# A change to a kernel

A Trainium2 kernel in raw Bass. Each change is traced through the code before it is run; then its result is given, and at the end why.

## The inputs

From the reference program:

~~~python
kernel_name = 'mk_lm_tower_d1_tok_ids4096_r4_5703ee'
_drawn_inputs = setup_inputs
def setup_inputs(seed: int=0):
    np.random.seed(seed)
    _w = jnp.asarray
    def _rec_inputs():
        import jax
        import jax.numpy as jnp
        _rk = jax.random.key(seed)
        x = jax.random.randint(jax.random.fold_in(_rk, 1), (4, 512), 0, 50399, jnp.int32)
        return x
    x = _rec_inputs()
    def _L0_tok_setup():
        import jax, jax.numpy as jnp
        import numpy as np
        SHARDS = 8
        VOCAB = 12600
        VS = VOCAB // SHARDS
        D = 1024
        SEQ = 512
        B = 4
        key = jax.random.key(seed)
        k1, k2, k3 = jax.random.split(key, 3)
        x = jax.random.randint(k1, (B, SEQ), 0, VOCAB, dtype=jnp.int32)
        kernel = jax.random.normal(k2, (SHARDS, VS, D), jnp.float32) * (1.0 / np.sqrt(VOCAB))
        bias = jnp.zeros((D,), jnp.float32)
        pos_emb = jax.random.normal(k3, (SEQ, D), jnp.float32) * 0.02
        return {'x': x, 'kernel': kernel, 'bias': bias, 'pos_emb': pos_emb}
    _L0_tok_all = _L0_tok_setup()
    _L0_tok_in = {k: v for k, v in _L0_tok_all.items() if k in ('kernel', 'bias', 'pos_emb')}
    del _L0_tok_all
    def _L0_attn_setup():
        import jax, jax.numpy as jnp
        import numpy as np
        B, S, EMB = (2, 512, 1024)
        NHEADS, KVHEADS, HEAD_D = (32, 8, 128)
        SPLITS = (NHEADS * HEAD_D, KVHEADS * HEAD_D, KVHEADS * HEAD_D)
        key = jax.random.key(seed)
        k1, k2, k3 = jax.random.split(key, 3)
        q = jax.random.normal(k1, (B, S, EMB), dtype=jnp.float32)
        w_qkv = jax.random.normal(k2, (sum(SPLITS), EMB), dtype=jnp.float32) * 0.02
        w_dense = jax.random.normal(k3, (EMB, NHEADS * HEAD_D), dtype=jnp.float32) * 0.02
        return {'q': q, 'w_qkv': w_qkv, 'w_dense': w_dense}
    _L0_attn_all = _L0_attn_setup()
    _L0_attn_in = {k: v for k, v in _L0_attn_all.items() if k in ('w_qkv', 'w_dense')}
    del _L0_attn_all
    def _L0_ffn_setup():
        import jax, jax.numpy as jnp
        import numpy as np
        B, L, H, Dh, M = (4, 512, 16, 64, 256)
        D = H * Dh
        key = jax.random.key(seed)
        kx, ku, kd, kp = jax.random.split(key, 4)
        x = jax.random.normal(kx, (B, L, D), dtype=jnp.float32)
        up = jax.random.normal(ku, (H, Dh, M), dtype=jnp.float32)
        down = jax.random.normal(kd, (H, M, Dh), dtype=jnp.float32)
        perm = jax.random.permutation(kp, D)
        return {'x': x, 'up': up, 'down': down, 'perm': perm}
    _L0_ffn_all = _L0_ffn_setup()
    _L0_ffn_in = {k: v for k, v in _L0_ffn_all.items() if k in ('up', 'down', 'perm')}
    del _L0_ffn_all
    return {'x': x, 'L0_tok_kernel': _L0_tok_in['kernel'], 'L0_tok_bias': _L0_tok_in['bias'], 'L0_tok_pos_emb': _L0_tok_in['pos_emb'], 'L0_attn_w_qkv': _L0_attn_in['w_qkv'], 'L0_attn_w_dense': _L0_attn_in['w_dense'], 'L0_ffn_up': _L0_ffn_in['up'], 'L0_ffn_down': _L0_ffn_in['down'], 'L0_ffn_perm': _L0_ffn_in['perm']}
def setup_inputs(seed=0):
    import zlib
    import numpy as np
    out = dict(_drawn_inputs(seed))
    spreads = {'L0_tok_bias': (0.0, 0.1)}
    factors = {'L0_tok_pos_emb': 3.367}
    for name, (base, spread) in spreads.items():
        noise = np.random.default_rng([zlib.crc32(name.encode()), seed]).standard_normal(out[name].shape)
        drawn = base * np.exp(spread * noise) if base else spread * noise
        out[name] = jnp.asarray(drawn.astype(out[name].dtype))
    for name, factor in factors.items():
        out[name] = (out[name] * factor).astype(out[name].dtype)
    return out
~~~

## The kernel

This version passes the check below. Parts that the changes do not touch are left out, as marked.

~~~python
from collections import namedtuple
from contextlib import ExitStack
import concourse.bass as bass
from concourse import mybir
F32 = mybir.dt.float32
F32R = mybir.dt.float32r
BF16 = mybir.dt.bfloat16
I32 = mybir.dt.int32
U32 = mybir.dt.uint32
ALU = mybir.AluOpType
ACT = mybir.ActivationFunctionType
P = 128
B, S, E = 4, 512, 1024
G, HQ, D = 8, 4, 128
KT = E // P
TT = S // P
SHARDS, VS = 8, 1575
VOCAB = SHARDS * VS
HEADS, DH, MH = 16, 64, 256
PAIRS = HEADS // 2
EDGE = 2 * (SHARDS - 1) + 1
SCALE = float(D) ** -0.5
EPS = 1e-5
LOWEST = -3.0e38
RAW, RW = 4, 11
P_OFF = [0, 128, 384, 768]
P_LEN = 1280
SC_AT = [(0, 0), (0, 256), (1, 0), (2, 0)]
PT_OFF = [0, 512, 896]
PT_LEN = 1152
Step = namedtuple("Step", "kind b g i")
FIRST = ("S0 N0 Q2 H0 H1 Ta0 H2 Tb0 S1 Q3 H3 N1 H4 H5 Ta1 H6 Tb1 S2 H7 Q0 N2 PV0 Ta2 Tb2 S3 PV1 K N3 Q1 Ta3 "
         "PV2 Tb3 V PV3 VT")
MID = ("S0 N0 Q2 D0 Ta0 D1 Tb0 S1 N1 Q3 D2 Ta1 D3 Tb1 S2 D4 D5 N2 D6 D7 PV0 Ta2 Q0 Tb2 S3 PV1 K N3 Q1 Ta3 "
       "PV2 Tb3 V PV3 VT")
STATS = ("S0 N0 Q2 D0 Ta0 D1 Tb0 S1 N1 Q3 D2 Ta1 D3 Tb1 S2 D4 D5 N2 D6 D7 Z0 PV0 Z1 Ta2 Z2 Q0 Z3 Tb2 S3 Z4 PV1 K "
# ... lines 37 to 39 left out
MLP = ("S0 N0 Q2 q D0 Ta0 f D1 Tb0 S1 N1 Q3 D2 Ta1 D3 Tb1 S2 p F D4 D5 N2 D6 r D7 u0 PV0 u1 "
       "Ta2 u2 Q0 u3 Tb2 S3 P PV1 o N3 K R Ta3 U0 PV2 U1 Tb3 U2 Q1 U3 V PV3 VT")
GATHER = ("S0 N0 Q2 q A D0 Ta0 D1 Tb0 S1 N1 Q3 G0 D2 Ta1 D3 Tb1 S2 G1 D4 D5 N2 D6 G2 D7 PV0 Ta2 Q0 Tb2 S3 PV1 G3 K N3 Q1 "
          "Ta3 PV2 Tb3 V PV3 VT")
EMBED = ("S0 N0 Q2 D0 B0 Ta0 D1 B1 Tb0 S1 N1 Q3 D2 B2 Ta1 D3 B3 Tb1 S2 D4 D5 N2 D6 D7 B4 PV0 B5 Ta2 Q0 B6 Tb2 S3 B7 "
         "PV1 K N3 Q1 Ta3 PV2 Tb3 V PV3 VT")
TURN = ("S0 N0 Q2 D0 Ta0 La D1 Tb0 S1 N1 Lb Q3 X0 Ta1 D2 X1 Tb1 S2 D3 D4 N2 X2 D5 X3 D6 X4 D7 X5 PV0 X6 Ta2 X7 Tb2 S3 "
        "PV1 Q0 N3 K Q1 Ta3 PV2 Tb3 V PV3 VT")
LAST = ("S0 N0 Q2 D0 Ta0 D1 Tb0 S1 N1 Q3 W D2 D3 Ta1 D4 Tb1 S2 D5 D6 N2 D7 PV0 Ta2 Tb2 S3 PV1 PV2 N3 Ta3 Tb3 PV3")
START = "A G0 G1 G2 G3 B0 B1 B2 B3 B4 B5 B6 B7 La Lb X0 X1 X2 X3 X4 X5 X6 X7 Q0 K Q1 V VT"
REST = "D0 D1 D2 D3 D4 Z0 Z1 D5 Z2 Z3 D6 D7 Z4 Z5 Z6 Z7 Y0 Y1"
def unit(order, b, g):
    n = 8 * b + g
    out = []
    for t in order.split():
        kind = t.rstrip("0123456789")
        i = int(t[len(kind):] or 0)
        pair = 2 * (g - 1)
        if kind in ("S", "N", "Ta", "Tb", "PV") or t in ("Q2", "Q3"):
            out.append(Step(kind, b, g, i))
        elif kind in ("Q", "K", "V", "VT"):
            out.append(Step(kind, (n + 1) // 8, (n + 1) % 8, i))
        elif kind == "D":
            out.append(Step(kind, (n - 1) // 8, (n - 1) % 8, i))
        elif kind == "H":
            out.append(Step(kind, b, 0, i))
        elif kind in ("A", "G", "B", "La", "Lb", "X"):
            out.append(Step(kind, b + 1, 0, i))
        elif kind in ("Z", "Y"):
            out.append(Step(kind, b - 1, 0, i))
        elif kind == "W":
            out.append(Step(kind, b, 0, 0))
        elif kind in ("f", "p", "r", "o"):
            out.append(Step(kind.upper(), b - 1, 0, pair))
        elif kind in ("F", "P", "R"):
            out.append(Step(kind, b - 1, 0, pair + 1))
        elif kind == "q":
            if pair > 0 and b > 0:
                out.append(Step("O", b - 1, 0, pair - 1))
        elif kind == "u":
            out.append(Step("U", b - 1, 0, 4 * pair + i))
        elif kind == "U":
            out.append(Step("U", b - 1, 0, 4 * (pair + 1) + i))
    return out
# ... lines 84 to 103 left out
STEPS = schedule()
JOBS = ("Q", "K", "V", "D", "H", "Z", "Y", "B", "X", "U", "O", "end U", "end O")
class Tally:
    def __init__(self):
        jobs = [s for s in STEPS if s.kind in JOBS]
        self.at = {s: n for n, s in enumerate(STEPS)}
        self.job = {s: n for n, s in enumerate(jobs)}
        self.qk = {s: n for n, s in enumerate(s for s in jobs if s.kind in ("Q", "K"))}
        self.tiles, self.tile, user = [], {}, []
# ... lines 113 to 130 left out
            self.tiles += own
            user += [s] * len(own)
        self.user, self.splits, place = user, {s: [] for s in STEPS}, 0
        for m in range(RW, len(self.tiles)):
            place = max(place, self.at[user[m - RW]])
            self.splits[STEPS[place]].append(m)
def tower_kernel(nc, x_cols, x_row, table, bias, pos, edge_cols, w_qkv, w_dense, w_up, w_down, perm_cols, out):
    scratch = nc.dram_tensor("h1_rows", [E, S], F32).ap()
    weights = {"qkv": w_qkv, "dense": w_dense, "up": w_up, "down": w_down}
    tally = Tally()
    job, splits, tiles = tally.job, tally.splits, tally.tiles
    NT = len(tiles)
    def bank(s):
        return job[s] % 2
    def full(s):
        return job[s] + 1
    def before(s):
        return job[s] // 2
    def head(s):
        return 4 * (8 * s.b + s.g) + s.i
    def turn_a(s):
        return 9 * (8 * s.b + s.g) + {"VT": 0, "Ta": 1 + 2 * s.i, "Tb": 2 + 2 * s.i}[s.kind]
    def turn_b(s):
        return 5 * (8 * s.b + s.g) + {"VT": 0, "Ta": 1 + s.i}[s.kind]
    ctx = ExitStack()
    with ctx:
        def sb(name, shape, dt, at=ctx):
            return at.enter_context(nc.sbuf_tensor(name, shape, dt))
        def ps(name, shape, dt=F32):
            return ctx.enter_context(nc.psum_tensor(name, shape, dt))
        def sem(name):
            return ctx.enter_context(nc.semaphore(name))
# ... lines 163 to 167 left out
        hacc = sb("hacc", [P, KT, S], F32)
# ... lines 169 to 186 left out
        prob = sb("prob", [P, P_LEN], F32)
# ... lines 188 to 196 left out
        ones = sb("ones", [P, P], F32)
        edges = sb("edges", [96, E], BF16)
        coef = sb("coef", [96, B * S], BF16)
        edge_consts = sb("edge_consts", [96, 3], F32)
        xi = sb("xi", [P, B * TT], I32)
        rows = sb("rows", [P, B * TT], I32)
        perm = sb("perm", [P, KT], I32)
        perm_out = sb("perm_out", [P, B, KT], I32)
        stats = sb("stats", [P, TT, 2, 6], F32)
        moments = sb("moments", [P, TT, 2], F32)
        var_eps = sb("var_eps", [P, TT], F32)
        inv_var = sb("inv_var", [P, TT], F32)
        rstd = sb("rstd", [P, TT], F32)
        shift = sb("shift", [P, TT], F32)
# ... lines 211 to 220 left out
            h_tok = sb("h_tok", [P, TT, E], F32, own)
            row_buf = sb("row_buf", [P, E], F32, own)
# ... lines 223 to 229 left out
        pv = ps("pv", [P, S])
        fb = ps("fb", [P, 2, S])
        const_in = sem("const_in")
        edge_in = sem("edge_in")
        edge_step = sem("edge_step")
        rows_ready = sem("rows_ready")
        zeroed = sem("zeroed")
        selected = sem("selected")
        pos_in = sem("pos_in")
        gathered = sem("gathered")
        h_step = sem("h_step")
        rstd_done = sem("rstd_done")
        row_ready = sem("row_ready")
        job_full = sem("job_full")
# ... lines 244 to 247 left out
        w_ready = sem("w_ready")
# ... lines 249 to 278 left out
        apart = sem("apart")
        end_weights = sem("end_weights")
        end_turned = [sem(f"end_turned{p}") for p in range(PAIRS)]
        end_centred = sem("end_centred")
        end_scaled = sem("end_scaled")
        def free(s):
            return bank_free[bank(s)], job[s] // 2 + 1
        block = ctx.enter_context(nc.Block())
        @block.sync
        def _(sp):
            def load(m):
                name, index = tiles[m]
                sp.dma_start(w_raw[:, m % RAW, :], weights[name][index]).then_inc(w_in[m % RAW], 16)
            sp.dma_start(xi[:, :], x_cols).then_inc(const_in, 16)
            sp.dma_start(perm[:, :], perm_cols).then_inc(const_in, 16)
            for part in range(3):
                at = slice(32 * part, 32 * part + 32)
                sp.dma_start(edge_consts[at, :], edge_cols).then_inc(const_in, 16)
                sp.dma_start(hacc[at, 0:4, :].rearrange("p a n -> p (a n)").bitcast(I32),
                             x_row.partition_broadcast(32)).then_inc(const_in, 16)
            for c in range(TT):
                sp.dma_start(h_tok[:, c, :], pos[c * P:(c + 1) * P, :]).then_inc(pos_in, 16)
            sp.wait_ge(zeroed, 1)
            shards = table.rearrange("(s v) e -> s v e", v=VS)
            n = SHARDS - 1
            for part in range(3):
                at = 32 * part
                sp.dma_start(row_buf[at:at + n, :], shards[0:n, VS - 1, :]).then_inc(edge_in, 16)
                sp.dma_start(row_buf[at + n:at + 2 * n, :], shards[1:SHARDS, 0, :]).then_inc(edge_in, 16)
                sp.dma_start(row_buf[at + 2 * n:at + EDGE, :], bias).then_inc(edge_in, 16)
            for m in range(RAW):
                load(m)
            for m in range(RW):
                sp.wait_ge(w_ready, m + 1)
                load(m + RAW)
            for s in STEPS:
                if s.kind == "A" and s.b > 0:
                    sp.wait_ge(job_full, full(Step("O", s.b - 2, 0, PAIRS - 1) if s.b > 1 else Step("H", 0, 0, 7)))
                    for c in range(TT):
                        sp.dma_start(h_tok[:, c, :], pos[c * P:(c + 1) * P, :]).then_inc(pos_in, 16)
                if s.kind == "D" and s.g == G - 1:
                    if s.i == 0 and s.b > 0:
                        sp.wait_ge(turned[0], 64 * s.b)
                        sp.wait_ge(turned[1], 64 * s.b)
                    sp.wait_ge(*free(s))
                    sp.dma_start(scratch[s.i * P:(s.i + 1) * P, :], hacc[:, s.i, :]).then_inc(stored, 16)
                if s.kind == "W":
                    sp.wait_ge(job_full, full(Step("Q", s.b, G - 1, HQ - 1)))
                    for p in range(PAIRS):
                        sp.dma_start(end_up[:, p, :], w_up[p]).then_inc(end_weights, 16)
                        sp.dma_start(end_down[:, p, :], w_down[p]).then_inc(end_weights, 16)
                for m in splits[s]:
                    if m + RAW < NT:
                        sp.wait_ge(w_ready, m + 1)
                        load(m + RAW)
        @block.tensor
        def _(pe):
            def product(dst, a_hi, a_lo, b_hi, b_lo, first, last):
                pe.matmul(dst, a_hi, b_hi, start=first, stop=False)
                pe.matmul(dst, a_hi, b_lo, start=False, stop=False)
                return pe.matmul(dst, a_lo, b_hi, start=False, stop=last)
# ... lines 340 to 353 left out
            def turn(at, c, t, j):
                return pe.transpose(tp[:, at, c:c + P], prob[:, P_OFF[t] + j * P:P_OFF[t] + (j + 1) * P], ident[:, :])
# ... lines 356 to 369 left out
            def start_job(s):
                if before(s) > 0:
                    pe.wait_ge(bank_free[bank(s)], before(s))
                return fb[:, bank(s), :]
            def four(dst, blocks):
                for j in range(4):
                    mm = pe.transpose(dst[:, j * P:(j + 1) * P], blocks(j), ident[:, :])
                mm.then_inc(job_full, 1)
            pe.wait_ge(zeroed, 4)
            pe.wait_ge(selected, 2)
            for s in STEPS:
# ... lines 381 to 437 left out
                elif s.kind == "Z":
                    half, c = s.i // 4, s.i % 4
                    if c == 0:
                        pe.wait_ge(*free(Step("D", s.b, G - 1, 4 * half + 3)))
                    four(start_job(s), lambda j: hacc[:, 4 * half + j, c * P:(c + 1) * P])
                elif s.kind == "Y":
                    pe.wait_ge(root_diag if s.i else mean_diag, s.b + 1)
                    dst = start_job(s)
                    pe.matmul(dst, ones[:, :], hp[:, 0, :] if s.i else y_raw[:, :], start=True, stop=True)\
                        .then_inc(job_full, 1)
                elif s.kind == "B":
                    c, half = s.i // 2, s.i % 2
                    if s.i == 0:
                        pe.wait_ge(edge_step, 9)
                    dst = start_job(s)
                    pe.matmul(dst, coef[:, s.b * S + c * P:s.b * S + (c + 1) * P], edges[:, half * S:(half + 1) * S],
                              start=True, stop=True).then_inc(job_full, 1)
                elif s.kind == "X":
                    c, half = s.i // 2, s.i % 2
                    if half == 0:
                        pe.wait_ge(row_ready, 4 * s.b + (c + 1))
                    four(start_job(s), lambda j: row_buf[:, (4 * half + j) * P:(4 * half + j + 1) * P])
                elif s.kind == "U":
                    p, w = s.i // 4, s.i % 4
                    m = tally.tile[s]
                    if w == 0:
                        pe.wait_ge(y_ready, PAIRS * s.b + p + 1)
                        pe.wait_ge(w_ready, m + 1)
                    dst = start_job(s)
                    cols = slice(w * P, (w + 1) * P)
                    product(dst, w_hi[:, m % RW, cols], w_lo[:, m % RW, cols], y_hi[:, :], y_lo[:, :], True, True)\
                        .then_inc(job_full, 1)
                elif s.kind == "end U":
                    p, w = s.i // 4, s.i % 4
# ... lines 472 to 484 left out
                elif s.kind == "O":
# ... lines 486 to 488 left out
                    for w in range(4):
# ... lines 490 to 492 left out
                        mm = product(dst, w_hi[:, m % RW, cols], w_lo[:, m % RW, cols], g_hi[:, w, :], g_lo[:, w, :],
                                     w == 0, w == 3)
                    mm.then_inc(job_full, 1)
        @block.scalar
        def _(act):
            copy = ACT.Copy
            def split(m):
                act.wait_ge(w_in[m % RAW], 16 * (m // RAW + 1))
                act.activation(w_hi[:, m % RW, :], w_raw[:, m % RAW, :], copy).then_inc(w_rounded, 1)
            def normalise_tokens(b, c):
                if c > 0:
                    act.wait_ge(job_full, full(Step("X", b, 0, 2 * c - 1)))
                act.activation(row_buf[:, :], h_tok[:, c, :], ACT.Identity,
                               scale=rstd[:, c:c + 1], bias=shift[:, c:c + 1]).then_inc(row_ready, 1)
            for m in range(RW):
                split(m)
            for s in STEPS:
                if s.kind == "S":
                    act.wait_ge(max_ready, head(s) + 1)
# ... lines 512 to 552 left out
                elif s.kind == "Y":
                    act.wait_ge(job_full, full(s))
                    act.activation((rstd2 if s.i else mean2)[:, :], fb[:, bank(s), :], copy)\
                       .then_inc(bank_free[bank(s)], 1)
                elif s.kind == "Z" and s.i == 7:
                    act.wait_ge(stat_step, 6 * s.b + 6)
                    act.activation(root2[:, :], inv_var2[:, :], ACT.Sqrt).then_inc(root_done, 1)
                elif s.kind == "La":
                    act.wait_ge(h_step, 15 * s.b + 14)
                    act.activation(rstd[:, :], inv_var[:, :], ACT.Sqrt).then_inc(rstd_done, 1)
                elif s.kind == "Lb":
                    act.wait_ge(h_step, 15 * s.b + 15)
                    normalise_tokens(s.b, 0)
                elif s.kind == "X":
                    c, half = s.i // 2, s.i % 2
                    act.wait_ge(job_full, full(s))
                    act.activation(xn_hi[:, 4 * half:4 * half + 4, c * P:(c + 1) * P],
                                   fb[:, bank(s), :].rearrange("p (j t) -> p j t", j=4), copy).then_inc(x_hi, 1)
                    if half == 1 and c + 1 < TT:
                        normalise_tokens(s.b, c + 1)
                elif s.kind == "P":
                    n = PAIRS * s.b + s.i
                    act.wait_ge(scaled, n + 1)
                    if n > 0:
                        act.wait_ge(job_full, full(Step("U", (n - 1) // PAIRS, 0, 4 * ((n - 1) % PAIRS) + 3)))
                    act.activation(y_hi[:, :], y_raw[:, :], copy).then_inc(y_rounded, 1)
                elif s.kind == "U":
                    p, w = s.i // 4, s.i % 4
                    n = 2 * (PAIRS * s.b + p)
                    act.wait_ge(job_full, full(s))
                    if n > 0 or w > 1:
                        act.wait_ge(g_low_dve if w % 2 else g_low_pool, n + w // 2)
# ... lines 585 to 589 left out
                elif s.kind == "end U":
                    p, w = s.i // 4, s.i % 4
                    if p > 1 and w == 0:
                        act.wait_ge(job_full, full(Step("end O", s.b, 0, p - 2)))
                    act.wait_ge(job_full, full(s))
                    act.activation(end_g[:, s.i % PAIRS, :], fb[:, bank(s), :], ACT.Gelu)\
                       .then_inc(bank_free[bank(s)], 1)
                for m in splits[s]:
                    act.wait_ge(job_full, full(tally.user[m - RW]))
                    split(m)
        @block.vector
        def _(dve):
            dve.memset(row_buf[:, :], 0.0).then_inc(zeroed, 1)
            for t, value in ((mask[:, :], 0.0), (ident[:, :], 0.0), (ones[:, :], 1.0)):
                dve.memset(t, value).then_inc(zeroed, 1)
            dve.memset(pt3_hi[:, :, :].bitcast(F32), 0.0).then_inc(zeroed, 1)
            dve.memset(pt3_lo[:, :, :].bitcast(F32), 0.0).then_inc(pv_free, 1)
            dve.wait_ge(const_in, 128)
            dve.tensor_scalar(rows[:, :], xi[:, :], 0, VOCAB - 1, ALU.max, ALU.min).then_inc(rows_ready, 1)
            steps = [0]
            def step(ins):
                ins.then_inc(edge_step, 1)
                steps[0] += 1
                dve.wait_ge(edge_step, steps[0])
            dve.wait_ge(edge_in, 144)
            edge_rows = row_buf[0:96, :]
            step(dve.tensor_scalar(edge_rows, edge_rows, edge_consts[:, 2:3], None, ALU.mult))
            step(dve.tensor_copy(edges[:, :], edge_rows))
            step(dve.tensor_tensor(edge_rows, edge_rows, edges[:, :], ALU.subtract))
            step(dve.tensor_copy(edges[32:64, :], row_buf[32:64, :]))
            step(dve.tensor_copy(edges[64:96, :], row_buf[64:96, :]))
            step(dve.tensor_tensor(row_buf[64:96, :], row_buf[64:96, :], edges[64:96, :], ALU.subtract))
            step(dve.tensor_copy(edges[64:96, :], row_buf[64:96, :]))
            step(dve.tensor_scalar(coef[:, :], hacc[0:96, 0:4, :].rearrange("p a n -> p (a n)").bitcast(I32),
                                   edge_consts[:, 0:1], edge_consts[:, 1:2], ALU.mult, ALU.is_ge))
            for b in range(B):
                ins = dve.tensor_scalar(perm_out[:, b, :], perm[:, :], b * E, None, ALU.add)
            step(ins)
            dve.wait_ge(selected, 2)
            for s in STEPS:
                if s.kind == "S":
# ... lines 631 to 659 left out
                elif s.kind == "Tb":
                    r = s.i % 2
                    dve.wait_ge(tpa_hi, turn_a(s) + 1)
                    dve.tensor_tensor(pt_lo[:, r, 896:PT_LEN], tp[:, 0, 0:256], pt_hi[:, r, 896:PT_LEN],
                                      ALU.subtract).then_inc(tpa_free, 1)
                elif s.kind == "PV":
                    dve.wait_ge(at_rounded, head(s) + 1)
                    dve.tensor_tensor(at_lo[:, s.i, :], pv[:, :], at_hi[:, s.i, :], ALU.subtract).then_inc(pv_free, 1)
                elif s.kind in ("Q", "K"):
                    hi, lo = (k_hi[:, :], k_lo[:, :]) if s.kind == "K" else (q_hi[:, s.i % 2, :], q_lo[:, s.i % 2, :])
                    dve.wait_ge(split_hi, tally.qk[s] + 1)
                    dve.tensor_tensor(lo, fb[:, bank(s), :], hi, ALU.subtract).then_inc(bank_free[bank(s)], 1)
                elif s.kind == "VT":
                    dve.wait_ge(tpa_hi, turn_a(s) + 1)
                    dve.tensor_tensor(v_lo[:, 0:2, :], tp[:, 0, 0:256].rearrange("p (j d) -> p j d", j=2),
                                      v_hi[:, 0:2, :], ALU.subtract).then_inc(tpa_free, 1)
                    dve.wait_ge(tpb_hi, turn_b(s) + 1)
                    dve.tensor_tensor(v_lo[:, 2:4, :], tp[:, 1, 0:256].rearrange("p (j d) -> p j d", j=2),
                                      v_hi[:, 2:4, :], ALU.subtract).then_inc(tpb_free, 1)
                elif s.kind == "D":
                    if s.g == 0 and s.i % 4 == 0:
                        dve.wait_ge(*free(Step("H", s.b, 0, s.i + 3)))
                    dve.wait_ge(job_full, full(s))
                    dve.tensor_tensor(hacc[:, s.i, :], hacc[:, s.i, :], fb[:, bank(s), :], ALU.add)\
                       .then_inc(bank_free[bank(s)], 1)
                elif s.kind == "Z":
# ... lines 686 to 688 left out
                    if s.i == 7:
# ... lines 690 to 704 left out
                        for n in range(TT):
                            ins = dve.tensor_scalar(hp[:, 0, n * P:(n + 1) * P], ident[:, :], root2[:, n:n + 1], None,
                                                    ALU.mult)
                        ins.then_inc(root_diag, 1)
                elif s.kind == "B":
                    c, half = s.i // 2, s.i % 2
                    at = h_tok[:, c, half * S:(half + 1) * S]
                    if s.i == 0:
                        dve.wait_ge(gathered, 64 * s.b + 64)
                    dve.wait_ge(job_full, full(s))
                    dve.tensor_tensor(at, at, fb[:, bank(s), :], ALU.add).then_inc(bank_free[bank(s)], 1)
                    dve.wait_ge(*free(s))
                    dve.bn_stats(stats[:, c, half, :], at).then_inc(h_step, 1)
                    if half == 1:
                        dve.wait_ge(h_step, 15 * s.b + (3 * c + 2))
                        dve.sem_inc(apart, 1)
                        dve.bn_aggr(moments[:, c, :], stats[:, c, :, :]).then_inc(h_step, 1)
                elif s.kind == "La":
                    dve.wait_ge(h_step, 15 * s.b + 12)
                    dve.tensor_scalar(var_eps[:, :], moments[:, :, 1], EPS, None, ALU.add).then_inc(h_step, 1)
                    dve.wait_ge(h_step, 15 * s.b + 13)
                    dve.reciprocal(inv_var[:, :], var_eps[:, :]).then_inc(h_step, 1)
                elif s.kind == "Lb":
                    dve.wait_ge(rstd_done, s.b + 1)
                    dve.scalar_tensor_tensor(out=shift[:, :], in0=moments[:, :, 0], scalar=-1.0, in1=rstd[:, :],
                                             op0=ALU.mult, op1=ALU.mult).then_inc(h_step, 1)
                elif s.kind == "X":
                    c, half = s.i // 2, s.i % 2
                    at = (slice(None), slice(4 * half, 4 * half + 4), slice(c * P, (c + 1) * P))
                    dve.wait_ge(x_hi, 8 * s.b + (s.i + 1))
                    dve.tensor_tensor(xn_lo[at], fb[:, bank(s), :].rearrange("p (j t) -> p j t", j=4),
                                      xn_hi[at], ALU.subtract).then_inc(bank_free[bank(s)], 1)
                elif s.kind == "P":
                    n = PAIRS * s.b + s.i
# ... lines 739 to 770 left out
        def _(pool):
# ... lines 772 to 774 left out
            pool.affine_select(out=ident[:, :], in_=ident[:, :], compare_op=ALU.not_equal, fill=1.0,
                               base=0, pattern=[[-1, P]], channel_multiplier=1).then_inc(selected, 1)
            def low(m):
                pool.wait_ge(w_rounded, m + 1)
                pool.tensor_tensor(w_lo[:, m % RW, :], w_raw[:, m % RAW, :], w_hi[:, m % RW, :], ALU.subtract)\
                    .then_inc(w_ready, 1)
            for s in STEPS:
                if s.kind == "G":
                    pool.wait_ge(rows_ready, 1)
                    pool.wait_ge(pos_in, 64 * s.b + 64)
                    pool.indirect_dma_start(
                        out=h_tok[:, s.i, :], out_offset=None, in_=table,
                        in_offset=bass.IndirectOffsetOnAxis(
                            ap=rows[:, TT * s.b + s.i:TT * s.b + s.i + 1].bitcast(U32), axis=0),
                        compute_op=ALU.add).then_inc(gathered, 16)
                    if s.b == 0 and s.i == TT - 1:
                        for m in range(RW):
                            low(m)
                elif s.kind == "end F":
                    if s.i == 0:
                        pool.wait_ge(stored, 128 * B)
                    pool.indirect_dma_start(
                        out=end_rows[:, s.i, :], out_offset=None, in_=scratch,
                        in_offset=bass.IndirectOffsetOnAxis(ap=perm[:, s.i:s.i + 1].bitcast(U32), axis=0))\
                        .then_inc(end_turned[s.i], 16)
                elif s.kind == "end O":
                    pool.wait_ge(*free(s))
                    pool.indirect_dma_start(
                        out=out, out_offset=bass.IndirectOffsetOnAxis(ap=perm_out[:, s.b, s.i:s.i + 1].bitcast(U32),
# ... lines 804 to 816 left out
                elif s.kind == "U" and s.i % 2 == 0:
                    w = s.i % 4
                    pool.wait_ge(g_rounded, 32 * s.b + s.i + 1)
                    pool.tensor_tensor(g_lo[:, w, :], g_raw[:, 0, :], g_hi[:, w, :], ALU.subtract)\
                        .then_inc(g_low_pool, 1)
                elif s.kind == "O":
                    n = PAIRS * s.b + s.i
                    pool.wait_ge(*free(s))
                    pool.wait_ge(edge_step, 9)
                    pool.indirect_dma_start(
                        out=out, out_offset=bass.IndirectOffsetOnAxis(ap=perm_out[:, s.b, s.i:s.i + 1].bitcast(U32),
                                                                      axis=0),
                        in_=hp[:, n % 2, :], in_offset=None).then_inc(scattered[n % 2], 16)
                for m in splits[s]:
                    low(m)
            pool.wait_ge(scattered[0], 16 * B * PAIRS // 2)
            pool.wait_ge(scattered[1], 16 * B * PAIRS // 2)
def kernel(x, L0_tok_kernel, L0_tok_bias, L0_tok_pos_emb, L0_attn_w_qkv, L0_attn_w_dense,
           L0_ffn_up, L0_ffn_down, L0_ffn_perm):
# ... lines 836 to 839 left out
    x_cols = x.reshape(B * TT, P).T
    x_row = x.reshape(1, B * S)
    table = np.asarray(L0_tok_kernel).reshape(VOCAB, E)
    edge_cols = np.zeros((32, 3), np.float32)
    edge_cols[:, 1], edge_cols[:, 2] = 1, 1
    n = SHARDS - 1
    for s in range(n):
        edge_cols[s, 0:2] = 1, (s + 1) * VS
        edge_cols[n + s, 0:2] = -1, 1 - (s + 1) * VS
    edge_cols[2 * n] = 0, 0, SHARDS
    w = np.asarray(L0_attn_w_qkv).reshape(G * (HQ + 2), D, KT, P).transpose(0, 2, 3, 1)
    order = []
    for g in range(G):
# ... lines 853 to 864 left out
    perm_cols = np.asarray(L0_ffn_perm).reshape(KT, P).T
# ... lines 866 to 873 left out
    args = [nc.dram_tensor(f"in_{name}", a.shape, mybir.dt.from_np(a.dtype), kind="ExternalInput").ap()
            for name, a in arrays.items()]
    out = nc.dram_tensor("out_rows", [B * E, S], F32, kind="ExternalOutput").ap()
# ... lines 877 to 881 left out
~~~

## The check

Each version is built for the chip and then run in the instruction-level simulator with its race detector on. The run must end, and the outputs must be finite and agree with the reference within bounds. A version can fail by a data race, a semaphore race, a deadlock, NaN or inf, wrong values, a read of memory that it has not written, or a refusal by the build. The simulator fills memory that was never written with NaN and refuses most reads of bytes that still belong to an earlier tile.

## Change 1, to the kernel above

~~~diff
--- before.py
+++ after.py
@@ -18,7 +18,7 @@
 VOCAB = SHARDS * VS
 HEADS, DH, MH = 16, 64, 256
 PAIRS = HEADS // 2
-EDGE = 2 * (SHARDS - 1) + 1
+EDGE = 2 * (SHARDS - 1) + SHARDS
 SCALE = float(D) ** -0.5
 EPS = 1e-5
 LOWEST = -3.0e38
@@ -43,10 +43,11 @@
           "Ta3 PV2 Tb3 V PV3 VT")
 EMBED = ("S0 N0 Q2 D0 B0 Ta0 D1 B1 Tb0 S1 N1 Q3 D2 B2 Ta1 D3 B3 Tb1 S2 D4 D5 N2 D6 D7 B4 PV0 B5 Ta2 Q0 B6 Tb2 S3 B7 "
          "PV1 K N3 Q1 Ta3 PV2 Tb3 V PV3 VT")
-TURN = ("S0 N0 Q2 D0 Ta0 La D1 Tb0 S1 N1 Lb Q3 X0 Ta1 D2 X1 Tb1 S2 D3 D4 N2 X2 D5 X3 D6 X4 D7 X5 PV0 X6 Ta2 X7 Tb2 S3 "
+TURN = ("S0 N0 Q2 D0 Ta0 La4 D1 Tb0 S1 N1 Lb4 Q3 X0 Ta1 D2 X1 Tb1 S2 D3 D4 N2 X2 D5 X3 D6 X4 D7 X5 PV0 X6 Ta2 X7 Tb2 S3 "
         "PV1 Q0 N3 K Q1 Ta3 PV2 Tb3 V PV3 VT")
 LAST = ("S0 N0 Q2 D0 Ta0 D1 Tb0 S1 N1 Q3 W D2 D3 Ta1 D4 Tb1 S2 D5 D6 N2 D7 PV0 Ta2 Tb2 S3 PV1 PV2 N3 Ta3 Tb3 PV3")
-START = "A G0 G1 G2 G3 B0 B1 B2 B3 B4 B5 B6 B7 La Lb X0 X1 X2 X3 X4 X5 X6 X7 Q0 K Q1 V VT"
+START = ("A G0 G1 G2 G3 B0 B1 La0 B2 Lb0 B3 La1 X0 X1 Lb1 B4 B5 La2 X2 X3 Lb2 B6 B7 La3 X4 X5 Lb3 X6 X7 Q0 K Q1 "
+         "V VT")
 REST = "D0 D1 D2 D3 D4 Z0 Z1 D5 Z2 Z3 D6 D7 Z4 Z5 Z6 Z7 Y0 Y1"
 def unit(order, b, g):
     n = 8 * b + g
@@ -131,9 +132,13 @@
             self.tiles += own
             user += [s] * len(own)
         self.user, self.splits, place = user, {s: [] for s in STEPS}, 0
+        for m in range(RW):
+            first = Step("X", 0, 0, min(m // 2 * 2 + 1, 7)) if m < 8 else Step("Q", 0, 0, 0)
+            self.splits[first].append(m)
         for m in range(RW, len(self.tiles)):
             place = max(place, self.at[user[m - RW]])
             self.splits[STEPS[place]].append(m)
+        self.la = {s: n for n, s in enumerate(s for s in STEPS if s.kind == "La")}
 def tower_kernel(nc, x_cols, x_row, table, bias, pos, edge_cols, w_qkv, w_dense, w_up, w_down, perm_cols, out):
     scratch = nc.dram_tensor("h1_rows", [E, S], F32).ap()
     weights = {"qkv": w_qkv, "dense": w_dense, "up": w_up, "down": w_down}
@@ -197,7 +202,7 @@
         ones = sb("ones", [P, P], F32)
         edges = sb("edges", [96, E], BF16)
         coef = sb("coef", [96, B * S], BF16)
-        edge_consts = sb("edge_consts", [96, 3], F32)
+        edge_consts = sb("edge_consts", [96, 2], F32)
         xi = sb("xi", [P, B * TT], I32)
         rows = sb("rows", [P, B * TT], I32)
         perm = sb("perm", [P, KT], I32)
@@ -230,14 +235,21 @@
         pv = ps("pv", [P, S])
         fb = ps("fb", [P, 2, S])
         const_in = sem("const_in")
+        xi_in = sem("xi_in")
+        x_row_in = sem("x_row_in")
         edge_in = sem("edge_in")
         edge_step = sem("edge_step")
         rows_ready = sem("rows_ready")
         zeroed = sem("zeroed")
         selected = sem("selected")
-        pos_in = sem("pos_in")
-        gathered = sem("gathered")
-        h_step = sem("h_step")
+        coef_rest = sem("coef_rest")
+        pos_in = [sem(f"pos_in{c}") for c in range(TT)]
+        gathered = [sem(f"gathered{c}") for c in range(TT)]
+        h_added = sem("h_added")
+        h_stats = sem("h_stats")
+        h_moments = sem("h_moments")
+        var_step = sem("var_step")
+        shift_done = sem("shift_done")
         rstd_done = sem("rstd_done")
         row_ready = sem("row_ready")
         job_full = sem("job_full")
@@ -281,6 +293,8 @@
         end_turned = [sem(f"end_turned{p}") for p in range(PAIRS)]
         end_centred = sem("end_centred")
         end_scaled = sem("end_scaled")
+        def normal(b, c):
+            return prob[:, 0:E] if b == 0 and c % 2 else row_buf[:, :]
         def free(s):
             return bank_free[bank(s)], job[s] // 2 + 1
         block = ctx.enter_context(nc.Block())
@@ -289,15 +303,17 @@
             def load(m):
                 name, index = tiles[m]
                 sp.dma_start(w_raw[:, m % RAW, :], weights[name][index]).then_inc(w_in[m % RAW], 16)
-            sp.dma_start(xi[:, :], x_cols).then_inc(const_in, 16)
-            sp.dma_start(perm[:, :], perm_cols).then_inc(const_in, 16)
+            def positions():
+                for c in range(TT):
+                    sp.dma_start(h_tok[:, c, :], pos[c * P:(c + 1) * P, :]).then_inc(pos_in[c], 16)
+            def token_row(at, t0, t1, done):
+                sp.dma_start(hacc[at, 0:4, :].rearrange("p a n -> p (a n)")[:, t0:t1].bitcast(I32),
+                             x_row[:, t0:t1].partition_broadcast(32)).then_inc(done, 16)
+            sp.dma_start(xi[:, :], x_cols).then_inc(xi_in, 16)
             for part in range(3):
                 at = slice(32 * part, 32 * part + 32)
                 sp.dma_start(edge_consts[at, :], edge_cols).then_inc(const_in, 16)
-                sp.dma_start(hacc[at, 0:4, :].rearrange("p a n -> p (a n)").bitcast(I32),
-                             x_row.partition_broadcast(32)).then_inc(const_in, 16)
-            for c in range(TT):
-                sp.dma_start(h_tok[:, c, :], pos[c * P:(c + 1) * P, :]).then_inc(pos_in, 16)
+                token_row(at, 0, S, const_in)
             sp.wait_ge(zeroed, 1)
             shards = table.rearrange("(s v) e -> s v e", v=VS)
             n = SHARDS - 1
@@ -305,17 +321,17 @@
                 at = 32 * part
                 sp.dma_start(row_buf[at:at + n, :], shards[0:n, VS - 1, :]).then_inc(edge_in, 16)
                 sp.dma_start(row_buf[at + n:at + 2 * n, :], shards[1:SHARDS, 0, :]).then_inc(edge_in, 16)
-                sp.dma_start(row_buf[at + 2 * n:at + EDGE, :], bias).then_inc(edge_in, 16)
+                sp.dma_start(row_buf[at + 2 * n:at + EDGE, :], bias.partition_broadcast(SHARDS)).then_inc(edge_in, 16)
+            positions()
             for m in range(RAW):
                 load(m)
-            for m in range(RW):
-                sp.wait_ge(w_ready, m + 1)
-                load(m + RAW)
+            sp.dma_start(perm[:, :], perm_cols).then_inc(x_row_in, 16)
+            for part in range(3):
+                token_row(slice(32 * part, 32 * part + 32), S, B * S, x_row_in)
             for s in STEPS:
                 if s.kind == "A" and s.b > 0:
                     sp.wait_ge(job_full, full(Step("O", s.b - 2, 0, PAIRS - 1) if s.b > 1 else Step("H", 0, 0, 7)))
-                    for c in range(TT):
-                        sp.dma_start(h_tok[:, c, :], pos[c * P:(c + 1) * P, :]).then_inc(pos_in, 16)
+                    positions()
                 if s.kind == "D" and s.g == G - 1:
                     if s.i == 0 and s.b > 0:
                         sp.wait_ge(turned[0], 64 * s.b)
@@ -447,8 +463,10 @@
                         .then_inc(job_full, 1)
                 elif s.kind == "B":
                     c, half = s.i // 2, s.i % 2
-                    if s.i == 0:
-                        pe.wait_ge(edge_step, 9)
+                    if s.b == 0 and s.i == 0:
+                        pe.wait_ge(edge_step, 7)
+                    if s.b == 1 and s.i == 0:
+                        pe.wait_ge(coef_rest, 1)
                     dst = start_job(s)
                     pe.matmul(dst, coef[:, s.b * S + c * P:s.b * S + (c + 1) * P], edges[:, half * S:(half + 1) * S],
                               start=True, stop=True).then_inc(job_full, 1)
@@ -456,7 +474,7 @@
                     c, half = s.i // 2, s.i % 2
                     if half == 0:
                         pe.wait_ge(row_ready, 4 * s.b + (c + 1))
-                    four(start_job(s), lambda j: row_buf[:, (4 * half + j) * P:(4 * half + j + 1) * P])
+                    four(start_job(s), lambda j: normal(s.b, c)[:, (4 * half + j) * P:(4 * half + j + 1) * P])
                 elif s.kind == "U":
                     p, w = s.i // 4, s.i % 4
                     m = tally.tile[s]
@@ -500,12 +518,12 @@
                 act.wait_ge(w_in[m % RAW], 16 * (m // RAW + 1))
                 act.activation(w_hi[:, m % RW, :], w_raw[:, m % RAW, :], copy).then_inc(w_rounded, 1)
             def normalise_tokens(b, c):
-                if c > 0:
+                if b > 0 and c > 0:
                     act.wait_ge(job_full, full(Step("X", b, 0, 2 * c - 1)))
-                act.activation(row_buf[:, :], h_tok[:, c, :], ACT.Identity,
+                elif c > 1:
+                    act.wait_ge(job_full, full(Step("X", b, 0, 2 * c - 3)))
+                act.activation(normal(b, c), h_tok[:, c, :], ACT.Identity,
                                scale=rstd[:, c:c + 1], bias=shift[:, c:c + 1]).then_inc(row_ready, 1)
-            for m in range(RW):
-                split(m)
             for s in STEPS:
                 if s.kind == "S":
                     act.wait_ge(max_ready, head(s) + 1)
@@ -558,17 +576,18 @@
                     act.wait_ge(stat_step, 6 * s.b + 6)
                     act.activation(root2[:, :], inv_var2[:, :], ACT.Sqrt).then_inc(root_done, 1)
                 elif s.kind == "La":
-                    act.wait_ge(h_step, 15 * s.b + 14)
-                    act.activation(rstd[:, :], inv_var[:, :], ACT.Sqrt).then_inc(rstd_done, 1)
+                    cs = slice(s.i, s.i + 1) if s.i < TT else slice(0, TT)
+                    act.wait_ge(var_step, 2 * tally.la[s] + 2)
+                    act.activation(rstd[:, cs], inv_var[:, cs], ACT.Sqrt).then_inc(rstd_done, 1)
                 elif s.kind == "Lb":
-                    act.wait_ge(h_step, 15 * s.b + 15)
-                    normalise_tokens(s.b, 0)
+                    act.wait_ge(shift_done, tally.la[Step("La", *s[1:])] + 1)
+                    normalise_tokens(s.b, s.i % TT)
                 elif s.kind == "X":
                     c, half = s.i // 2, s.i % 2
                     act.wait_ge(job_full, full(s))
                     act.activation(xn_hi[:, 4 * half:4 * half + 4, c * P:(c + 1) * P],
                                    fb[:, bank(s), :].rearrange("p (j t) -> p j t", j=4), copy).then_inc(x_hi, 1)
-                    if half == 1 and c + 1 < TT:
+                    if s.b > 0 and half == 1 and c + 1 < TT:
                         normalise_tokens(s.b, c + 1)
                 elif s.kind == "P":
                     n = PAIRS * s.b + s.i
@@ -595,7 +614,8 @@
                     act.activation(end_g[:, s.i % PAIRS, :], fb[:, bank(s), :], ACT.Gelu)\
                        .then_inc(bank_free[bank(s)], 1)
                 for m in splits[s]:
-                    act.wait_ge(job_full, full(tally.user[m - RW]))
+                    if m >= RW:
+                        act.wait_ge(job_full, full(tally.user[m - RW]))
                     split(m)
         @block.vector
         def _(dve):
@@ -604,27 +624,28 @@
                 dve.memset(t, value).then_inc(zeroed, 1)
             dve.memset(pt3_hi[:, :, :].bitcast(F32), 0.0).then_inc(zeroed, 1)
             dve.memset(pt3_lo[:, :, :].bitcast(F32), 0.0).then_inc(pv_free, 1)
-            dve.wait_ge(const_in, 128)
+            dve.wait_ge(xi_in, 16)
             dve.tensor_scalar(rows[:, :], xi[:, :], 0, VOCAB - 1, ALU.max, ALU.min).then_inc(rows_ready, 1)
+            def coefficients(t0, t1):
+                return dve.tensor_scalar(coef[:, t0:t1],
+                                         hacc[0:96, 0:4, :].rearrange("p a n -> p (a n)")[:, t0:t1].bitcast(I32),
+                                         edge_consts[:, 0:1], edge_consts[:, 1:2], ALU.mult, ALU.is_ge)
             steps = [0]
             def step(ins):
                 ins.then_inc(edge_step, 1)
                 steps[0] += 1
                 dve.wait_ge(edge_step, steps[0])
+            dve.wait_ge(const_in, 96)
+            step(coefficients(0, S))
             dve.wait_ge(edge_in, 144)
-            edge_rows = row_buf[0:96, :]
-            step(dve.tensor_scalar(edge_rows, edge_rows, edge_consts[:, 2:3], None, ALU.mult))
-            step(dve.tensor_copy(edges[:, :], edge_rows))
-            step(dve.tensor_tensor(edge_rows, edge_rows, edges[:, :], ALU.subtract))
-            step(dve.tensor_copy(edges[32:64, :], row_buf[32:64, :]))
-            step(dve.tensor_copy(edges[64:96, :], row_buf[64:96, :]))
-            step(dve.tensor_tensor(row_buf[64:96, :], row_buf[64:96, :], edges[64:96, :], ALU.subtract))
-            step(dve.tensor_copy(edges[64:96, :], row_buf[64:96, :]))
-            step(dve.tensor_scalar(coef[:, :], hacc[0:96, 0:4, :].rearrange("p a n -> p (a n)").bitcast(I32),
-                                   edge_consts[:, 0:1], edge_consts[:, 1:2], ALU.mult, ALU.is_ge))
-            for b in range(B):
-                ins = dve.tensor_scalar(perm_out[:, b, :], perm[:, :], b * E, None, ALU.add)
-            step(ins)
+            step(dve.tensor_copy(edges[:, :], row_buf[0:96, :]))
+            for part in (1, 2):
+                for again in range(part):
+                    at = slice(32 * part, 32 * part + 32)
+                    if again > 0:
+                        step(dve.tensor_copy(edges[at, :], row_buf[at, :]))
+                    step(dve.tensor_tensor(row_buf[at, :], row_buf[at, :], edges[at, :], ALU.subtract))
+                step(dve.tensor_copy(edges[at, :], row_buf[at, :]))
             dve.wait_ge(selected, 2)
             for s in STEPS:
                 if s.kind == "S":
@@ -669,6 +690,12 @@
                     hi, lo = (k_hi[:, :], k_lo[:, :]) if s.kind == "K" else (q_hi[:, s.i % 2, :], q_lo[:, s.i % 2, :])
                     dve.wait_ge(split_hi, tally.qk[s] + 1)
                     dve.tensor_tensor(lo, fb[:, bank(s), :], hi, ALU.subtract).then_inc(bank_free[bank(s)], 1)
+                    if s == Step("K", 0, 0, 0):
+                        dve.wait_ge(x_row_in, 64)
+                        coefficients(S, B * S).then_inc(coef_rest, 1)
+                        for b in range(B):
+                            ins = dve.tensor_scalar(perm_out[:, b, :], perm[:, :], b * E, None, ALU.add)
+                        ins.then_inc(coef_rest, 1)
                 elif s.kind == "VT":
                     dve.wait_ge(tpa_hi, turn_a(s) + 1)
                     dve.tensor_tensor(v_lo[:, 0:2, :], tp[:, 0, 0:256].rearrange("p (j d) -> p j d", j=2),
@@ -709,25 +736,27 @@
                 elif s.kind == "B":
                     c, half = s.i // 2, s.i % 2
                     at = h_tok[:, c, half * S:(half + 1) * S]
-                    if s.i == 0:
-                        dve.wait_ge(gathered, 64 * s.b + 64)
+                    if half == 0:
+                        dve.wait_ge(gathered[c], 16 * s.b + 16)
                     dve.wait_ge(job_full, full(s))
                     dve.tensor_tensor(at, at, fb[:, bank(s), :], ALU.add).then_inc(bank_free[bank(s)], 1)
                     dve.wait_ge(*free(s))
-                    dve.bn_stats(stats[:, c, half, :], at).then_inc(h_step, 1)
+                    dve.bn_stats(stats[:, c, half, :], at).then_inc(h_stats, 1)
                     if half == 1:
-                        dve.wait_ge(h_step, 15 * s.b + (3 * c + 2))
-                        dve.sem_inc(apart, 1)
-                        dve.bn_aggr(moments[:, c, :], stats[:, c, :, :]).then_inc(h_step, 1)
+                        dve.wait_ge(h_stats, 8 * s.b + s.i + 1)
+                        dve.bn_aggr(moments[:, c, :], stats[:, c, :, :]).then_inc(h_moments, 1)
                 elif s.kind == "La":
-                    dve.wait_ge(h_step, 15 * s.b + 12)
-                    dve.tensor_scalar(var_eps[:, :], moments[:, :, 1], EPS, None, ALU.add).then_inc(h_step, 1)
-                    dve.wait_ge(h_step, 15 * s.b + 13)
-                    dve.reciprocal(inv_var[:, :], var_eps[:, :]).then_inc(h_step, 1)
+                    cs = slice(s.i, s.i + 1) if s.i < TT else slice(0, TT)
+                    n = 2 * tally.la[s]
+                    dve.wait_ge(h_moments, TT * s.b + min(s.i + 1, TT))
+                    dve.tensor_scalar(var_eps[:, cs], moments[:, cs, 1], EPS, None, ALU.add).then_inc(var_step, 1)
+                    dve.wait_ge(var_step, n + 1)
+                    dve.reciprocal(inv_var[:, cs], var_eps[:, cs]).then_inc(var_step, 1)
                 elif s.kind == "Lb":
-                    dve.wait_ge(rstd_done, s.b + 1)
-                    dve.scalar_tensor_tensor(out=shift[:, :], in0=moments[:, :, 0], scalar=-1.0, in1=rstd[:, :],
-                                             op0=ALU.mult, op1=ALU.mult).then_inc(h_step, 1)
+                    cs = slice(s.i, s.i + 1) if s.i < TT else slice(0, TT)
+                    dve.wait_ge(rstd_done, tally.la[Step("La", *s[1:])] + 1)
+                    dve.scalar_tensor_tensor(out=shift[:, cs], in0=moments[:, cs, 0], scalar=-1.0, in1=rstd[:, cs],
+                                             op0=ALU.mult, op1=ALU.mult).then_inc(shift_done, 1)
                 elif s.kind == "X":
                     c, half = s.i // 2, s.i % 2
                     at = (slice(None), slice(4 * half, 4 * half + 4), slice(c * P, (c + 1) * P))
@@ -781,15 +810,12 @@
             for s in STEPS:
                 if s.kind == "G":
                     pool.wait_ge(rows_ready, 1)
-                    pool.wait_ge(pos_in, 64 * s.b + 64)
+                    pool.wait_ge(pos_in[s.i], 16 * s.b + 16)
                     pool.indirect_dma_start(
                         out=h_tok[:, s.i, :], out_offset=None, in_=table,
                         in_offset=bass.IndirectOffsetOnAxis(
                             ap=rows[:, TT * s.b + s.i:TT * s.b + s.i + 1].bitcast(U32), axis=0),
-                        compute_op=ALU.add).then_inc(gathered, 16)
-                    if s.b == 0 and s.i == TT - 1:
-                        for m in range(RW):
-                            low(m)
+                        compute_op=ALU.add).then_inc(gathered[s.i], 16)
                 elif s.kind == "end F":
                     if s.i == 0:
                         pool.wait_ge(stored, 128 * B)
@@ -822,7 +848,7 @@
                 elif s.kind == "O":
                     n = PAIRS * s.b + s.i
                     pool.wait_ge(*free(s))
-                    pool.wait_ge(edge_step, 9)
+                    pool.wait_ge(coef_rest, 2)
                     pool.indirect_dma_start(
                         out=out, out_offset=bass.IndirectOffsetOnAxis(ap=perm_out[:, s.b, s.i:s.i + 1].bitcast(U32),
                                                                       axis=0),
@@ -840,13 +866,13 @@
     x_cols = x.reshape(B * TT, P).T
     x_row = x.reshape(1, B * S)
     table = np.asarray(L0_tok_kernel).reshape(VOCAB, E)
-    edge_cols = np.zeros((32, 3), np.float32)
-    edge_cols[:, 1], edge_cols[:, 2] = 1, 1
+    edge_cols = np.zeros((32, 2), np.float32)
+    edge_cols[:, 1] = 1
     n = SHARDS - 1
     for s in range(n):
-        edge_cols[s, 0:2] = 1, (s + 1) * VS
-        edge_cols[n + s, 0:2] = -1, 1 - (s + 1) * VS
-    edge_cols[2 * n] = 0, 0, SHARDS
+        edge_cols[s] = 1, (s + 1) * VS
+        edge_cols[n + s] = -1, 1 - (s + 1) * VS
+    edge_cols[2 * n:2 * n + SHARDS] = 0, 0
     w = np.asarray(L0_attn_w_qkv).reshape(G * (HQ + 2), D, KT, P).transpose(0, 2, 3, 1)
     order = []
     for g in range(G):
~~~

### Trace

1. Hunks in order.
- `EDGE` goes from 15 to 22.
- `TURN` uses `La4`, `Lb4`; `START` interleaves B, La, Lb and X per chunk.
- `Tally`: tiles 0..10 join `splits` at X(0) steps and Q(0,0,0); new `la` index.
- `edge_consts` becomes [96, 2].
- New semaphores `xi_in`, `x_row_in`, `coef_rest`, `pos_in[c]`, `gathered[c]`, and five that replace `h_step`.
- `normal(b, c)` gives `prob[:, 0:E]` for odd chunks of batch 0.
- SP: the token row is loaded in two parts, bias is broadcast over 8 rows, the `w_ready` prologue loop is removed.
- PE: B waits `edge_step` 7 or `coef_rest` 1; X reads `normal`.
- ACT: new waits in `normalise_tokens`, La and Lb; the prologue `split` loop is removed.
- DVE: `coefficients` in two parts, edge split rewritten, the second part and `perm_out` moved to K(0,0,0), `apart` increment removed.
- Pool: per-chunk waits, prologue `low` removed, O waits `coef_rest` 2.
- Host: `edge_cols` has 2 columns.

2. DMA counts. `xi_in`: one DMA, wait 16. `const_in`: 3 `edge_consts` plus 3 `token_row`, 96, wait 96. `edge_in`: 9 DMAs, 144. `x_row_in`: `perm` plus 3, 64, wait 64. `pos_in[c]` and `gathered[c]`: one DMA per batch, waits 16, 32, 48, 64 for b = 0..3. The Trainium skill, "DMA: Bandwidth & Descriptors", warns that a partial count on a shared semaphore can pass before data lands; each wait here is the full total.

3. Edge values. Bias lands in rows 14..21 of each 32-row part; `edge_cols[14:22] = 0, 0` gives 0·x ≥ 0 = 1, so eight bias rows replace one row times 8. Rows 22..31 hold zero data with coefficient 0 ≥ 1 = 0. `edge_step`: coefficients 1, copy 2; part 1: subtract 3, copy 4; part 2: subtract 5, copy 6, subtract 7, copy 8. The three parts hold hi, mid, lo as before, and both inputs of each subtract start on the same partition. The total is 8, not 7.

4. Does `pe.wait_ge(edge_step, 7)` cover the last writer of `edges`? Value 7 comes from the second subtract into `row_buf[64:96]`. The last `dve.tensor_copy(edges[at, :], row_buf[at, :])` on partitions 64..95 raises it to 8. The B0 matmul reads `edges[:, 0:512]` over all 96 partitions. Its other waits: `zeroed` 4 and `selected` 2 come earlier than the copy; B0 is job 0 as `START` reads, so `before(s)` is 0 and `start_job` waits for nothing; B1 is job 1, `before` = 0 too. In the passing version the count was 7 edge steps, coefficients 8, `perm_out` 9, and the wait was 9, above the last `edges` write. Now no semaphore links the copy at step 8 to the matmuls B0 and B1. `step` makes only DVE wait for 8. The Trainium skill, "Trainium Architecture — The Big Picture", states that engines run in parallel and synchronise only through semaphores. PE is released at the same moment the copy begins, so the read of `edges[64:96]` is unordered with its write on every schedule. From B2 on, `bank_free` from DVE's B0 add closes it. This is a data race in SBUF.

5. Weight prologue. `splits`: m = 0,1 at X1; 2,3 at X3; 4,5 at X5; 6,7 at X7; 8,9,10 at Q(0,0,0). Could Q0 need a tile that ACT splits only after waiting for Q0? If Q0 uses `KT` = 8 tiles, these are 0..7, all split by X7; the tile list and the Q branches are left out. SP waits `w_ready` m+1 before `load(m + 4)`: m=0 refills slot 0 after `low(0)`; ACT's `split(4)` at X5 waits `w_in[0]` 32. ACT's split at X1 follows only `job_full` of X1, which needs no weights. Pool reaches `low(0)` after issuing G0..G3. The m ≥ 11 entries are appended after m < 11, so `w_rounded` and `w_ready` count in order provided tile 0's user is Q(0,0,0) or later. No cycle appears in the printed lines.

6. `la` numbering: La0..La3 of batch 0 give 0..3, La4 of batches 1..3 give 4..6. `var_step`: La0 waits 1, ACT waits 2; batch 1 waits 9 and 10; batch 3 waits 13 and 14. `h_stats` wait at b=0, i=1: 2; b=3, i=7: 32. `h_moments`: La0 waits 1, La3 waits 4, batch 1 waits 4+4 = 8. `rstd_done` and `shift_done` waits are la+1, one increment per La and Lb. All counts match.

7. `row_buf` and `prob` in batch 0. Lb0 writes `row_buf` after `shift_done` 1, which follows DVE's wait for `edge_step` 8, so the edge reads are complete. Lb1 writes `prob[:, 0:1024]`, within 1280. Lb2 waits X1 (2·2−3), the last reader of chunk 0 in `row_buf`; Lb3 waits X3, the last reader of chunk 1 in `prob`. `row_ready` rises 1..4 at Lb0..Lb3 and X0, X2, X4, X6 wait 1, 2, 3, 4; in `START` each Lb precedes its X, so no hang. The first softmax write of `prob` is left out; ACT waits `job_full` for X7 earlier in its stream. For b > 0, Lb4 gives c = 0 and the old chain holds.

8. `hacc` as staging. `coefficients(S, B * S)` reads `hacc[0:96, 1:4]` at K(0,0,0), after `x_row_in` 64. The H(0) writer of `hacc` is left out; H0 sits after S0, N0 and Q2, and Q2's job reuses banks that DVE frees after K, so an order is plausible but is not confirmed by printed lines. `coef_rest`: 1 after coefficients, 2 after the last `perm_out` instruction, both from DVE; PE's B(1) waits 1, Pool's O waits 2. The `perm` reads by the Pool gathers in left-out lines come many jobs after DVE's `x_row_in` wait.

9. The removed `dve.sem_inc(apart, 1)` stood between a wait and `bn_aggr`. No printed line waits on `apart`; other uses may lie in left-out lines. The Trainium skill does not say what purpose it serves. If the builder needs an instruction between that wait and `bn_aggr`, a refusal could come first, but no printed line shows this.

10. Operands: `bias.partition_broadcast(SHARDS)` repeats a DRAM source only, into 8 rows; column slices such as `moments[:, cs, 1]` are fp32 in SBUF, [128, 1] in batch 0 and [128, 4] in batches 1..3. `edge_consts` shrinks slightly; about twelve semaphores are added.

11. Weighing. The fault of step 4 is certain on every schedule and is met at the first matmul job, before any open item of steps 5, 7 and 8. A build refusal from step 9 is only possible. The forecast is a data race between DVE's last copy into `edges[64:96]` and the B0 matmul.

Verdict before the run: it fails with a data race (chance of passing: 4 in 100).

### Result

The version failed with a data race.

~~~text
RaceCondition: Single-core race (core 0)
READ(edges) without proper synchronization with prior op WRITE(edges) which is DVE instruction #15, but this READ is only synchronized with DVE instructions through #14.
Prior Instruction I-22917 : DVE TensorCopy wait:S[edge_step]>=7 out=[dt.bfloat16@edges_set+65536:[[1024, 32], [1, 1024]]] in=[dt.float32@row_buf_set+65536:[[1024, 32], [1, 1024]]]  update:S[edge_step]++1
Current Instruction I-1556 :  PE Matmult wait:S[edge_step]>=7 out=[dt.float32@fb_set:[[1024, 128], [1, 512]]] in=[dt.bfloat16@edges_set:[[1024, 96], [1, 512]], dt.bfloat16@coef_set:[[2048, 96], [1, 128]]] start_tensor_calc=True stop_tensor_calc=True tile_size=(128, 128) tile_position=(0, 0)  update:S[job_full]++1
~~~

## Trying a fix

Step 4 found this: prior I-22917 is the last `edges[at, :]` copy, DVE #15, partitions 64..95; current I-1556 is the B0 matmul. Both wait `edge_step` 7, so the matmul is synchronized only through #14. The printed steps total 8; PE must wait for 8.

~~~diff
--- before.py
+++ after.py
@@ -465,5 +465,5 @@
                     c, half = s.i // 2, s.i % 2
                     if s.b == 0 and s.i == 0:
-                        pe.wait_ge(edge_step, 7)
+                        pe.wait_ge(edge_step, 8)
                     if s.b == 1 and s.i == 0:
                         pe.wait_ge(coef_rest, 1)
~~~

Eight `step` calls run, so 8 is reachable and its increment comes from the last write of `edges`; the first coefficients precede it on DVE. PE's later matmuls follow in program order. The DVE stream needs no PE result before step 8, so no new hang arises. The remaining risk is a fault hidden until now: the staged `hacc`, `prob` as chunk buffer, or the moved weight splits, whose left-out neighbours are unseen. Passing is likely. Chance of passing: 82 in 100.

The patched version passed the check.

The pass confirms that waiting for the eighth increment orders the matmuls after the last write of `edges`, and that no other fault stops this check; the patched version was not run on a chip. The patch cures the fault and adds no order beyond it. It gives up no part of the change: batch 0 still starts without waiting for `coef_rest`. No other printed place needs the same mend.

## Why change 1 failed

Engines run in parallel and only semaphores order them. Before the change, the last `edges` copy was step 7 and PE waited for 9, so two later increments stood between them.

A chip is exposed too in the failing version: B0 and B1 can read the middle residual in place of the lowest one. The size of that error was not measured.

The trace in hindsight. Step 4 decided it, on the count of 8 from step 3. Step 10's "about twelve semaphores" is a rough count: 16 are declared and 3 removed, net 13.

Steps 5, 7 and 8 rested on left-out lines (tile list, first softmax write of `prob`, H writer of `hacc`). The patched version keeps those lines and drew no report from the simulator, which settles them for this check. Step 9's possible refusal is settled: the kernel built with that `dve.sem_inc(apart, 1)` removed.

To carry over. When a chain of instructions that each increment one semaphore changes in order or number, unroll any loop, count the increments again, and check that another engine's wait constant reaches the number of the last write to the buffer it reads, unless another wait covers that write.
